# A change to a kernel

A Trainium2 kernel in raw Bass. Each change is traced through the code before it is run; then its result is given, and at the end why.

## The inputs

From the reference program:

~~~python
kernel_name = 'mk_recurrent_d1_jaxref_r8_4da4af'
~~~

The reference program's inputs, by name, type and shape:

~~~text
L0_attn_x: float32 [8, 512, 128]
L0_attn_Wkqv: float32 [4, 128, 384]
L0_attn_Wm1: float32 [4, 128, 256]
L0_attn_bm1: float32 [4, 256]
L0_attn_Wm2: float32 [4, 128, 128]
L0_attn_bm2: float32 [4, 128]
L0_attn_gn_g: float32 [4, 128]
L0_attn_gn_b: float32 [4, 128]
L0_attn_Wf1: float32 [4, 128, 256]
L0_attn_bf1: float32 [4, 256]
L0_attn_Wf2: float32 [4, 256, 128]
L0_attn_bf2: float32 [4, 128]
L0_attn_ln_g: float32 [4, 128]
L0_attn_ln_b: float32 [4, 128]
L0_ffn_gate_w: float32 [128, 8]
L0_ffn_w1: float32 [8, 128, 512]
L0_ffn_b1: float32 [8, 512]
L0_ffn_w2: float32 [8, 512, 128]
L0_ffn_b2: float32 [8, 128]
~~~

## The kernel

This version passes the check below. Parts that the changes do not touch are left out, as marked.

~~~python
import concourse.bass as bass
from concourse import mybir
from contextlib import ExitStack
def retention_moe_kernel(nc, x, Wkqv, Wm1, bm1, Wm2, bm2, gn_g, gn_b, Wf1, bf1, Wf2, bf2, ln_g, ln_b,
                         gate_w, w1, b1, w2, b2, row_floor, out):
    f32 = mybir.dt.float32
    f32r = mybir.dt.float32r
    i32 = mybir.dt.int32
    u32 = mybir.dt.uint32
    ALU = mybir.AluOpType
    ACT = mybir.ActivationFunctionType
    AX = mybir.AxisListType.X
    B, S, D = x.shape
    L = Wkqv.shape[0]
    E, FF = w1.shape[0], w1.shape[2]
    P = 128
    C = S // P
    KF = FF // P
    NT = B * C
    TOK = B * S
    SLOT_TILES = (TOK + E * (P - 1)) // P
# ... lines 22 to 32 left out
    with ctx:
        def sb(name, shape, dt=f32):
            return ctx.enter_context(nc.sbuf_tensor(name, shape, dt))
        def sem(name):
            return ctx.enter_context(nc.semaphore(name))
        pair = ctx.enter_context(nc.psum_tensor("pair", [P, 2, 512], f32))
        bank = {k: ctx.enter_context(nc.psum_tensor(f"bank{k}", [P, 512], f32)) for k in range(2, 8)}
        x_sb = sb("x_sb", [P, NT, D])
        xn = sb("xn", [P, NT, ROW])
        htok = sb("htok", [P, NT, H1])
        hT = sb("hT", [P, B, S])
        moe_w1 = sb("moe_w1", [P, E, FF + KF])
        moe_w2 = sb("moe_w2", [P, E, KF, D])
        moe_b2 = sb("moe_b2", [P, E, D])
# ... lines 47 to 59 left out
        before = sb("before", [P, P])
        ones = sb("ones", [P, 2 * P])
# ... lines 62 to 65 left out
        gate_sb = sb("gate_sb", [P, E])
# ... lines 67 to 87 left out
        x_st = sb("x_st", [P, NT, 6])
        x_mv = sb("x_mv", [P, NT, 2])
        x_ve = sb("x_ve", [P, NT])
        x_rs = sb("x_rs", [P, NT])
        x_nb = sb("x_nb", [P, NT])
# ... lines 93 to 117 left out
        b1_rows = sb("b1_rows", [E * KF, P])
        fill_info = sb("fill_info", [P, TILES, 2])
        TE = NT * E
        r_lg = sb("r_lg", [P, NT, E])
        r_a = sb("r_a", [P, NT, E])
        r_c = sb("r_c", [P, NT, E])
        r_oh = sb("r_oh", [P, NT, E])
        r_tot = sb("r_tot", [P, E, NT])
        r_cum = sb("r_cum", [P, E, NT])
        r_mx = sb("r_mx", [P, NT])
        r_ix = sb("r_ix", [P, NT])
        r_sum = sb("r_sum", [P, NT])
        weight = sb("weight", [P, NT])
        posf = sb("posf", [P, NT])
        pos = sb("pos", [P, NT], i32)
        iota_e = sb("iota_e", [P, E])
        tile_at = sb("tile_at", [P, TILES])
        filled = sb("filled", [P, NT])
        r_prev = sb("r_prev", [P, E])
        r_n = sb("r_n", [P, E])
        r_nt = sb("r_nt", [P, E])
        r_end = sb("r_end", [P, E])
        r_base = sb("r_base", [P, E])
        r_k = sb("r_k", [P, E, NT])
        r_te = sb("r_te", [P, TILES, E])
# ... lines 143 to 147 left out
        xtT = sb("xtT", [P, P])
        w1_t = [sb(f"w1_t{i}", [P, FF + KF]) for i in range(RING)]
        h_T = sb("h_T", [P, FF])
        y_tok = moe_w1[:, :, :].rearrange("p e f -> p (e f)")[:, 0:B * S].rearrange("p (b s) -> p b s", b=B)
        th_y = xn
        x_in = [sem(f"x_in{b}") for b in range(B)]
        kqv_in, m1_in, rows_in, gate_in, floor_in = sem("kqv_in"), sem("m1_in"), sem("rows_in"), sem("gate_in"), sem("floor_in")
        w2_in, f1_in, f2_in, ln_in = sem("w2_in"), sem("f1_in"), sem("f2_in"), sem("ln_in")
        experts_in, bias1_in = sem("experts_in"), sem("bias1_in")
        const_made = sem("const_made")
        fill_made, filled_out = sem("fill_made"), sem("filled_out")
        col_made, ids_made = sem("col_made"), sem("ids_made")
        ln_chain, ln_var, ln_rstd = sem("ln_chain"), sem("ln_var"), sem("ln_rstd")
        ln_shift = sem("ln_shift")
        x_chain, x_var, x_rstd, x_shift = sem("x_chain"), sem("x_var"), sem("x_rstd"), sem("x_shift")
        xn_last = sem("xn_last")
        xn_done, pe_xT, xT_done, pe_gate = sem("xn_done"), sem("pe_xT"), sem("xT_done"), sem("pe_gate")
        pe_wT, wT_done, pe_prod, prod_done = sem("pe_wT"), sem("wT_done"), sem("pe_prod"), sem("prod_done")
        pe_rows, rows_done, pe_fb, fb_done = sem("pe_rows"), sem("rows_done"), sem("pe_fb"), sem("fb_done")
# ... lines 167 to 172 stand in the diff
        pe_g, pe_a, pe_w2, pe_gn, pe_f1 = sem("pe_g"), sem("pe_a"), sem("pe_w2"), sem("pe_gn"), sem("pe_f1")
        pe_z, pe_zT = sem("pe_z"), sem("pe_zT")
        S_part, S_done, q_done, A_done = sem("S_part"), sem("S_done"), sem("q_done"), sem("A_done")
        u_chain, u_done, uT_done = sem("u_chain"), sem("u_done"), sem("uT_done")
        gg_done, th_done, gt_done, act_done = sem("gg_done"), sem("th_done"), sem("gt_done"), sem("act_done")
        gs_chain, gs_done = sem("gs_chain"), sem("gs_done")
        gn_chain, gn_var, gn_rstd, gn_affine = sem("gn_chain"), sem("gn_var"), sem("gn_rstd"), sem("gn_affine")
        gn_done, y_done, G_done = sem("gn_done"), sem("y_done"), sem("G_done")
        z_half, part_made = sem("z_half"), sem("part_made")
        uT_split, y_high, y_split = sem("uT_split"), sem("y_high"), sem("y_split")
        z_done, hg_done, htok_done, hT_done = sem("z_done"), sem("hg_done"), sem("htok_done"), sem("hT_done")
        xt_in = [sem(f"xt_in{i}") for i in range(RING)]
        yt_out = [sem(f"yt_out{i}") for i in range(RING)]
        info_in, yt_weighed = sem("info_in"), sem("yt_weighed")
        w1_in = [sem(f"w1_in{i}") for i in range(RING)]
        pe_xt, xtT_done, pe_h, h_done = sem("pe_xt"), sem("xtT_done"), sem("pe_h"), sem("h_done")
        pe_y, yt_done = sem("pe_y"), sem("yt_done")
        y_in = [sem(f"y_in{b}") for b in range(B)]
        weight_set, e_silu = sem("weight_set"), sem("e_silu")
# ... lines 192 to 212 left out
            return 2 * (PARTS.index((what, l)) + 1)
        EARLY, LATE = range(2)
        PLACES = [(s, place) for s in range(B - 1, LB) for place in (EARLY, LATE)
                  if not (place == EARLY and s in (B, B + 7, B + 14))][:TURNS]
        assert len(PLACES) == TURNS
        def turn(l, t, place):
            at_ = (l * B + t, place)
            return PLACES.index(at_) if at_ in PLACES else None
        def turns_before(l, t, place):
            return sum(p < (l * B + t, place) for p in PLACES)
        def turned(count):
            return min(count, TILES)
        def parted(l, t):
            return turn(l, t, EARLY) is not None and l > 0
        def parted_steps(l, t):
            return sum(parted(k // B, k % B) for k in range(l * B + t + 1))
        def halves(l, t):
            return (0, 1) if parted(l, t) else (1, 0)
        def z_bank(n, half=None):
# ... lines 232 to 237 stand in the diff
            return 4 * min(n, LAST - 1) + 2 * max(n - LAST + 1, 0) + count
        def late(n, k):
            return divmod(n + k, B)
        def ring(i):
            return i % RING
        def rounds(i):
            return i // RING
        LAST_LAYER = LB - B
        NO_TILES = PLACES[-1][0] + 1
        ENDING = LB - 3
        assert NO_TILES <= ENDING
        LAST = LB - 1
        ENDING_B = ENDING % B
        SILU = (0, 1, 2, 4, 5, 7, 6, 3)
        SCALED = (0, 1, 2, 3)
        WEIGHED = (("scale", 5), ("scale", 7), ("bias", 5), ("bias", 7), ("scale", 6), ("bias", 6), ("x", 6), ("x", 7))
        TWICE = B // 2
        HALF = S // 2
        @block.sync
        def _(sp):
# ... lines 258 to 282 left out
            sp.dma_start(slots[:, :, 0:H1],
                         fill.unsqueeze(1).broadcast_to([P, TILES, H1])).then_inc(filled_out, 16)
# ... lines 285 to 294 left out
            sp.wait_ge(scattered, 16 * NT)
# ... lines 296 to 298 left out
            def load_tile(j):
# ... lines 300 to 303 left out
                e = sp.value_load(tile_e[0:1, j:j + 1], min_val=0, max_val=E - 1)
# ... lines 305 to 328 left out
        @block.gpsimd
        def _(pool):
            pool.memset(ones[:, :], 1.0).then_inc(const_made, 1)
            pool.memset(half_neg[:, :], -0.5).then_inc(const_made, 1)
            pool.memset(mean_of[:, :], 1.0 / D).then_inc(const_made, 1)
            pool.memset(mean_all[:, :], 1.0 / (D * S)).then_inc(const_made, 1)
            pool.wait_ge(const_made, 1)
            pool.affine_select(out=ident[:, :], in_=ones[:, 0:P], compare_op=ALU.is_equal, fill=0.0, base=0,
                               pattern=[[-1, P]], channel_multiplier=1).then_inc(const_made, 1)
            pool.affine_select(out=causal[:, :], in_=ones[:, 0:P], compare_op=ALU.is_ge, fill=0.0, base=0,
                               pattern=[[1, P]], channel_multiplier=-1).then_inc(const_made, 1)
            pool.affine_select(out=before[:, :], in_=ones[:, 0:P], compare_op=ALU.is_gt, fill=0.0, base=0,
                               pattern=[[1, P]], channel_multiplier=-1).then_inc(const_made, 1)
            pool.memset(eps_sb[:, :], EPS).then_inc(const_late, 1)
            pool.memset(fill, 0.0).then_inc(fill_made, 1)
            pool.memset(fill_info[:, :, 1], 0.0).then_inc(fill_made, 1)
            pool.iota(fill_info[:, :, 0].bitcast(i32), pattern=[[P, TILES]], base=TOK, channel_multiplier=1)\
                .then_inc(fill_made, 1)
            pool.memset(xn[:, :, D:H1], 1.0).then_inc(col_made, 1)
# ... lines 348 to 353 stand in the diff
                      allow_small_or_imprecise_dtypes=True).then_inc(ids_made, 1)
            pool.iota(filled[:, :], pattern=[[P, NT]], base=0, channel_multiplier=0,
                      allow_small_or_imprecise_dtypes=True).then_inc(ids_made, 1)
            def ln_pow(k, b):
                pool.wait_ge(ln_var, k + 1)
                pool.tensor_tensor(ln_rs[:, b % 2, :], ln_ve[:, b % 2, :], half_neg[:, :], ALU.pow)\
                    .then_inc(ln_rstd, 1)
            pool.wait_ge(const_made, 7)
            for b in range(B):
                of_b = slice(b * C, (b + 1) * C)
                pool.wait_ge(x_var, b + 1)
                pool.tensor_tensor(x_rs[:, of_b], x_ve[:, of_b], half_neg[:, :], ALU.pow).then_inc(x_rstd, 1)
            pool.wait_ge(prod_done, L)
            parts = [0]
            def split(whole, high, low):
                pool.tensor_copy(high, whole).then_inc(part_made, 1)
                parts[0] += 1
                pool.wait_ge(part_made, parts[0])
                pool.tensor_tensor(low, whole, high, ALU.subtract).then_inc(part_made, 1)
                parts[0] += 1
                pool.wait_ge(part_made, parts[0])
            def split_w(l):
                split(w_whole[l], all_w[:, l, 0, :], all_w[:, l, 1, :])
            def split_f1(l):
                split(all_f1[:, l, :], f1_parts[:, l, 0, :], f1_parts[:, l, 1, :])
# ... lines 379 to 386 stand in the diff
                start = sum(sum(SCATTERS[k]) for k in SCATTERS if k < t) + sum(SCATTERS[t][:place])
                if start == 0 and SCATTERS[t][place]:
                    pool.wait_ge(slots_found, 1)
                    pool.wait_ge(filled_out, 32)
                    pool.wait_ge(weight_set, 1)
                for k in range(start, start + SCATTERS[t][place]):
                    pool.indirect_dma_start(x_slots[:, :], bass.IndirectOffsetOnAxis(ap=pos[:, k:k + 1], axis=0),
                                            xn[:, k, :], None).then_inc(scattered, 16)
            def scale(b):
                pool.wait_ge(e_silu, SILU.index(b) + 1)
                pool.wait_ge(htok_done, LB - B + b + 1)
                y = y_tok[:, b, :].rearrange("p (c d) -> p c d", c=C)
                pool.tensor_tensor(y, y, htok[:, b * C:(b + 1) * C, 0:D], ALU.mult).then_inc(e_mul, 1)
            def store(b):
                if b == 0:
                    pool.wait_ge(out_seeded, 16)
                if b < ENDING_B:
                    pool.wait_ge(e_mul, SCALED.index(b) + 1)
                else:
                    pool.wait_ge(dve_out, 1)
                pool.dma_start(out[b].rearrange("(c p) d -> p c d", p=P),
                               y_tok[:, b, :].rearrange("p (c d) -> p c d", d=D), accum_op=ALU.add)\
# ... lines 409 to 411 left out
            def weigh_scale(b):
                pool.wait_ge(scattered, 16 * NT)
                pool.wait_ge(e_silu, SILU.index(b) + 1)
                pool.tensor_tensor(g_twice, y_twice, all_lg[:, L - 1, :].unsqueeze(1).broadcast_to([P, C, D]), ALU.mult)\
                    .then_inc(p_gl, 1)
            def weigh_bias(b):
                pool.wait_ge(p_gl, 1)
                pool.tensor_tensor(y_twice, y_twice, all_lb[:, L - 1, :].unsqueeze(1).broadcast_to([P, C, D]), ALU.mult)\
                    .then_inc(p_gl, 1)
            def store_bias(b):
                pool.wait_ge(out_seeded, 16)
                pool.wait_ge(p_gl, 2)
                pool.dma_start(out[b].rearrange("(c p) d -> p c d", p=P), y_twice, accum_op=ALU.add).then_inc(bias_added, 16)
            def scale_rows(n):
# ... lines 426 to 428 left out
                pool.tensor_tensor(zhat[:, b % 2, :, :], zhat[:, b % 2, :, :], g_twice, ALU.mult).then_inc(p_gl, 1)
            def store_rows(n):
# ... lines 431 to 433 left out
                pool.dma_start(out[b].rearrange("(c p) d -> p c d", p=P), zhat[:, b % 2, :, :], accum_op=ALU.add)\
# ... lines 435 to 438 left out
            def rows_scale(n):
                b, li = n % B, n // B
                if n < LAST_LAYER:
                    pool.wait_ge(pe_zT, n + 1)
                else:
                    pool.wait_ge(z_done, n + 1)
                pool.tensor_tensor(zhat[:, b % 2, :, :], zhat[:, b % 2, :, :],
                                   all_lg[:, li, :].unsqueeze(1).broadcast_to([P, C, D]), ALU.mult)\
                    .then_inc(hg_done, 1)
            def rows_shift(n):
                b, li = n % B, n // B
                pool.wait_ge(hg_done, n + 1)
                pool.tensor_tensor(htok[:, b * C:(b + 1) * C, 0:D], zhat[:, b % 2, :, :],
                                   all_lb[:, li, :].unsqueeze(1).broadcast_to([P, C, D]), ALU.add)\
                    .then_inc(htok_done, 1)
            def step(l, t):
                first = l == 0
                s = l * B + t
                if s >= LAG:
                    rows_scale(s - LAG)
                    rows_shift(s - LAG)
# ... lines 460 to 465 stand in the diff
                        split_f1(k)
# ... lines 467 to 472 stand in the diff
                if first and t == B - 1:
                    split_f1(L - 1)
                scatter(l, t, 2)
            def tile_rows(l, t, place):
                j = turn(l, t, place)
                if j is None or j < TILE_LAG:
                    return
                i = j - TILE_LAG
                if i == 0:
                    pool.wait_ge(info_in, 16)
                pool.wait_ge(yt_done, i + 1)
                pool.tensor_scalar(yt[ring(i)][:, :], yt[ring(i)][:, :], slot_info[:, i, 1:2], None, ALU.mult)\
                    .then_inc(yt_weighed, 1)
                pool.wait_ge(yt_weighed, i + 1)
                pool.indirect_dma_start(y_rows[:, :],
                                        bass.IndirectOffsetOnAxis(ap=slot_info[:, i, 0:1].bitcast(i32), axis=0),
                                        yt[ring(i)][:, :], None).then_inc(yt_out[ring(i)], 16)
            def ending():
# ... lines 491 to 522 left out
        def _(act):
            act.dma_start(wkqv_sb, Wkqv.rearrange("l p f -> p l f")).then_inc(kqv_in, 16)
            for b in range(B + 1):
# ... lines 526 to 532 left out
                if b:
                    act.wait_ge(pe_xT, b)
                    act.activation(hT[:, b - 1, :], pair[:, (b - 1) % 2, :], ACT.Copy).then_inc(xT_done, 1)
                if 1 <= b <= L:
                    act.wait_ge(pe_wT, b)
                    need(act, pe_prod, b - 2)
                    act.activation(wT_sb[(b - 1) % 2], bank[2 + (b - 1) % 2][:, 0:3 * D], ACT.Copy)\
# ... lines 540 to 575 left out
            def table(of, k):
                act.activation(table_of[:, k:k + 1], ones[:, 0:1], of)
# ... lines 578 to 602 left out
            def affine(n):
# ... lines 604 to 606 left out
                act.activation(gn_sc[:, :], gn_rs[:, :], ACT.Copy, scale=all_par[:, L - 1, GN_G:GN_G + 1]).then_inc(gn_late, 1)
# ... lines 608 to 619 left out
            def u_high(n):
                act.wait_ge(pe_uT, n + 1)
                act.activation(uT_h[:, :], bank[2][:, :], ACT.Copy).then_inc(uT_done, 1)
            def u_whole(n):
                act.wait_ge(pe_uT, n + 1)
                act.activation(uT_sb[:, :], bank[2][:, :], ACT.Copy).then_inc(uT_done, 1)
            def queries(l, t):
                if w := at(l, t, 0, B, LB):
                    act.wait_ge(pe_q, w[0] + 1)
                    act.activation(q_sb[:, :], pair[:, 0, :], ACT.Copy).then_inc(q_done, 1)
# ... lines 630 to 638 left out
                    n = w[0]
                    act.wait_ge(gn_affine, n + 1)
                    act.activation(y_sb[:, n % 2, :], bank[6][:, :], ACT.Identity, bias=gn_bi[:, :],
                                   scale=gn_sc[:, :]).then_inc(gn_done, 1)
            def step(l, t):
                first = l == 0
                s = l * B + t
                if not first or t < 2:
                    queries(l, t)
                if parted(l, t):
                    w = at(l, t, 2, B, LB)
                    act.wait_ge(y_done, w[0] + 1)
                    act.activation(y_h[:, :], y_sb[:, w[0] % 2, :], ACT.Copy).then_inc(y_high, 1)
                if not parted(l, t):
                    gate(l, t)
                layernorm(l, t)
                tile_gelu(late_turn_before(l, t))
                if parted(l, t):
                    gate(l, t)
# ... lines 658 to 663 stand in the diff
                if w and w[0] < LAST_LAYER:
                    n, b, li = w
                    act.wait_ge(pe_zT, n + 1)
                    act.activation(hT[:, b, :], bank[7][:, :], ACT.Identity, bias=all_par[:, li, LN_B:LN_B + 1],
                                   scale=all_par[:, li, LN_G:LN_G + 1]).then_inc(hT_done, 1)
                if s == NO_TILES:
                    silu(0)
                if s == NO_TILES:
# ... lines 672 to 677 stand in the diff
                if first and 1 <= t < B - 1:
                    queries(l, t + 1)
                residual(l, t)
                if turn(l + (t + 1) // B, (t + 1) % B, EARLY) is not None:
                    tile_gelu(turn(l, t, LATE))
            def ending():
                queries(*late(30, 0))
                residual(*late(28, 1))
                gate(*late(29, 1))
                table(ACT.Gelu, 0)
                gelu(*late(28, 2))
                table(ACT.Silu, 1)
                silu(4)
                silu(5)
                queries(*late(31, 0))
                u_whole(30)
                silu(7)
                silu(6)
                group_sums(29, L - 1)
# ... lines 697 to 722 left out
        def _(dve):
# ... lines 724 to 728 left out
            def ln_moments(k):
# ... lines 730 to 735 left out
                dve.tensor_scalar(ln_ve[:, b, :], ln_mv[:, b, :, 1], EPS, None, ALU.add)\
# ... lines 737 to 749 left out
            def ln_shifts(k, b):
                dve.wait_ge(ln_rstd, k + 1)
                dve.scalar_tensor_tensor(ln_nb[:, b % 2, :], ln_mv[:, b % 2, :, 0], -1.0, ln_rs[:, b % 2, :],
                                         ALU.mult, ALU.mult).then_inc(ln_shift, 1)
# ... lines 754 to 765 left out
            for b in range(B + 1):
# ... lines 767 to 772 left out
                if b:
                    dve.wait_ge(x_rstd, b)
                    dve.scalar_tensor_tensor(x_nb[:, of_last], x_mv[:, of_last, 0], -1.0, x_rs[:, of_last],
                                             ALU.mult, ALU.mult).then_inc(x_shift, 1)
# ... lines 777 to 781 left out
                if b:
                    k = b * C - 1
                    dve.wait_ge(x_shift, b)
                    dve.tensor_scalar(xn[:, k, 0:D], x_sb[:, k, :], x_rs[:, k:k + 1], x_nb[:, k:k + 1],
                                      ALU.mult, ALU.add).then_inc(xn_last, 1)
                if b < B:
                    dve.wait_ge(x_chain, chained)
                    dve.tensor_scalar(x_ve[:, of_b], x_mv[:, of_b, 1], EPS, None, ALU.add).then_inc(x_var, 1)
                if 4 <= b < 4 + L:
                    products(b - 4)
            dve.wait_ge(pe_rows, 1)
            dve.tensor_copy(rowsT[:, :], bank[6][:, 0:NROWS]).then_inc(rows_done, 1)
            dve.wait_ge(rows_done, 1)
            dve.tensor_scalar(all_par[:, :, GATE_B], bm1T[:, :, 1], 0.5, None, ALU.mult)
            dve.tensor_copy(all_par[:, :, VAL_B], bm1T[:, :, 0])
            dve.tensor_copy(all_par[:, :, W2_B], rowsT[:, R_BM2:R_BM2 + L])
            dve.tensor_copy(all_par[:, :, GN_G], rowsT[:, R_GG:R_GG + L])
            dve.tensor_tensor(all_par[:, :, GN_B], rowsT[:, R_GB:R_GB + L], rowsT[:, R_BF2:R_BF2 + L], ALU.add)
            dve.tensor_copy(all_par[:, :, LN_G], rowsT[:, R_LG:R_LG + L])
            dve.tensor_copy(all_par[:, :, LN_B], rowsT[:, R_LB:R_LB + L]).then_inc(par_done, 1)
            def gelu_bias():
                dve.wait_ge(pe_fb, 1)
                dve.tensor_tensor(all_par[:, :, F_B:F_B + 2], bf1T, bank[7][:, 0:2 * L]
                                  .rearrange("p (l k) -> p l k", k=2), ALU.subtract)
                dve.tensor_copy(moe_w1[:, :, FF:FF + KF], bank[7][:, 2 * L:2 * L + E * KF]
                                .rearrange("p (e k) -> p e k", k=KF)).then_inc(fb_done, 1)
            done = [0]
            def chain(inst):
# ... lines 810 to 858 stand in the diff
                chain(dve.tensor_tensor(r_te[:, :, :], tile_at[:, :].unsqueeze(2).broadcast_to([P, TILES, E]),
                                        r_end[:, :].unsqueeze(1).broadcast_to([P, TILES, E]), ALU.is_ge))
                chain(dve.tensor_reduce(tile_ef[:, :], r_te[:, :, :], AX, ALU.add))
                dve.tensor_scalar(tile_e[:, :], tile_ef[:, :], float(E - 1), None, ALU.min).then_inc(route_done, 1)
            u_pair = pair[:, :, 0:2 * H1].rearrange("p k (c w) -> p k c w", c=2)
            def tokens(v, b):
                return v[:, b * C:(b + 1) * C, 0:D]
            def weigh(what, b):
                g, y = tokens(th_y, b), y_tok[:, b, :].rearrange("p (c d) -> p c d", c=C)
                k = WEIGHED.index((what, b))
                if k == 0:
                    dve.wait_ge(scattered, 16 * NT)
                if what == "scale":
                    dve.wait_ge(e_silu, SILU.index(b) + 1)
                    dve.tensor_tensor(g, y, all_lg[:, L - 1, :].unsqueeze(1).broadcast_to([P, C, D]), ALU.mult)\
                        .then_inc(e_gl, 1)
                if what == "bias":
                    dve.wait_ge(e_gl, WEIGHED.index(("scale", b)) + 1)
                    dve.tensor_tensor(y, y, all_lb[:, L - 1, :].unsqueeze(1).broadcast_to([P, C, D]), ALU.mult)\
                        .then_inc(e_gl, 1)
                if what == "x":
                    dve.wait_ge(e_gl, WEIGHED.index(("bias", b)) + 1)
                    dve.tensor_tensor(y, y, x_sb[:, b * C:(b + 1) * C, :], ALU.add).then_inc(e_gl, 1)
            def centre(n, chunks=range(C)):
# ... lines 883 to 887 left out
                for c in chunks:
                    last = dve.scalar_tensor_tensor(g[:, c, :], z_bank(n, c // 2)[:, c * D:(c + 1) * D],
                                                    ln_mv[:, b % 2, c, 0:1], g[:, c, :], ALU.subtract, ALU.mult)
                last.then_inc(e_t, 1)
            def finish(n, centred, chunks=range(C)):
# ... lines 893 to 901 left out
                for c in chunks:
                    last = dve.scalar_tensor_tensor(y[:, c, :], g[:, c, :], ln_rs[:, b % 2, c:c + 1], y[:, c, :],
                                                    ALU.mult, ALU.add)
                last.then_inc(dve_out, 1)
            def state_sums(n):
                dve.wait_ge(pe_S, n + 1)
                dve.tensor_copy(S_sb[:, 0, :], pair[:, 1, 0:H1]).then_inc(S_part, 1)
                for c in range(1, C - 1):
                    dve.wait_ge(S_part, n * (C - 2) + c)
                    dve.tensor_tensor(S_sb[:, c, :], pair[:, 1, c * H1:(c + 1) * H1], S_sb[:, c - 1, :], ALU.add)\
                        .then_inc(S_part if c < C - 2 else S_done, 1)
            def mask(n):
                dve.wait_ge(pe_A, n + 1)
                dve.tensor_tensor(A_sb[:, :, :], pair[:, 0, :].rearrange("p (c i) -> p c i", c=C),
                                  causal[:, :].unsqueeze(1).broadcast_to([P, C, P]), ALU.mult).then_inc(A_done, 1)
            def gate_tanh(n):
                dve.wait_ge(gg_done, n + 1)
                dve.wait_ge(th_done, n + 1)
                dve.scalar_tensor_tensor(gg_sb[:, :], th_sb[:, :], 1.0, gg_sb[:, :], ALU.add, ALU.mult)\
                    .then_inc(gt_done, 1)
            def gated(n):
# ... lines 923 to 929 left out
                dve.scalar_tensor_tensor(gg_sb[:, :], bank[2][:, :], all_par[:, n // B, VAL_B:VAL_B + 1],
                                         gg_sb[:, :] if n < LAST - 1 else th_sb[:, :],
                                         ALU.add, ALU.mult).then_inc(act_done, 1)
            def normalise_u(n):
# ... lines 934 to 940 left out
                dve.scalar_tensor_tensor(two(rs2), row_sum, -1.0, two(rs1), ALU.mult, ALU.max)\
# ... lines 942 to 945 left out
                dve.tensor_tensor(u_sb[:, :, :].rearrange("p (k c) d -> p k c d", k=2), u_pair[:, :, :, 0:D],
                                  rs3[:, :].rearrange("p (k c) -> p k c", k=2).unsqueeze(3)
                                  .broadcast_to([P, 2, C // 2, D]), ALU.mult).then_inc(u_done, 1)
# ... lines 949 to 955 left out
            def group_mean(n, k):
# ... lines 957 to 959 left out
                dve.tensor_tensor(gs[:, 0:1], gs_mv[:, 0:1], all_par[:, n // B, W2_B:W2_B + 1], ALU.add)\
                    .then_inc(gs_chain, 1)
                dve.wait_ge(gs_chain, k + 3)
                dve.scalar_tensor_tensor(gs[:, 1:2], gs[:, 0:1], gs[:, 0:1], gs_mv[:, 1:2], ALU.mult, ALU.add)\
# ... lines 964 to 974 left out
            def last_y(half):
                part = slice(half * HALF, (half + 1) * HALF)
                dve.wait_ge(gn_done, LAST + half + 1)
                dve.scalar_tensor_tensor(y_sb[:, LAST % 2, part], pair[:, half, 0:HALF], gn_sc[:, :],
                                         y_sb[:, LAST % 2, part], ALU.mult, ALU.add).then_inc(y_done, 1)
            def late_y(n):
                dve.wait_ge(gn_done, n + 1)
                dve.scalar_tensor_tensor(y_sb[:, n % 2, :], bank[6][:, :], gn_sc[:, :], y_sb[:, n % 2, :],
                                         ALU.mult, ALU.add).then_inc(y_done, 1)
            def split_u(l, t):
                if w := at(l, t, 0, B, LB):
                    dve.wait_ge(uT_done, w[0] + 1)
                    dve.tensor_tensor(uT_l[:, :], bank[2][:, :], uT_h[:, :], ALU.subtract).then_inc(uT_split, 1)
            def gn_moments(l, t):
                if w := at(l, t, 1, B, LB):
                    n, b, _ = w
                    dve.wait_ge(pe_gn, n + 1)
                    dve.tensor_copy(gn_m[:, 0:2], means_bank(n)[:, 0:2]).then_inc(gn_chain, 1)
                    dve.wait_ge(gn_chain, gn_steps(n, 1))
                    dve.scalar_tensor_tensor(gn_nv[:, :], gn_m[:, 0:1], gn_m[:, 0:1], gn_m[:, 1:2],
                                             ALU.mult, ALU.subtract).then_inc(gn_chain, 1)
                    dve.wait_ge(gn_chain, gn_steps(n, 2))
                    dve.tensor_scalar(gn_ve[:, :], gn_nv[:, :], -1.0, EPS, ALU.mult, ALU.add).then_inc(gn_var, 1)
            def step(l, t):
                first = l == 0
                s = l * B + t
                state_sums(s)
                tile_out(l, t, EARLY)
                if parted(l, t):
# ... lines 1004 to 1021 stand in the diff
                    group_sums(s - 1)
# ... lines 1023 to 1046 stand in the diff
                gn_moments(*late(28, 1))
                split_u(*late(29, 0))
                gn_shift(*late(28, 1))
                z_stats(*late(27, 2))
                y_residual(*late(28, 1))
                state_sums(30)
                mask(30)
                z_moments(*late(27, 2))
                gate_tanh(29)
                normalise_u(30)
                gated(29)
                z_hat(*late(27, 2))
                weigh("scale", 5)
                state_sums(31)
                weigh("scale", 7)
                mask(31)
                weigh("bias", 5)
                weigh("bias", 7)
                gn_moments(*late(29, 1))
# ... lines 1066 to 1074 left out
                gn_moments(*late(30, 1))
# ... lines 1076 to 1084 left out
                gn_moments(*late(31, 1))
# ... lines 1086 to 1110 left out
            def gn_shift(l, t):
                if w := at(l, t, 1, B, LB):
                    n, b, li = w
                    dve.wait_ge(gn_rstd, n + 1)
                    dve.tensor_tensor(gn_sc[:, :], gn_rs[:, :], all_par[:, li, GN_G:GN_G + 1], ALU.mult)\
                        .then_inc(gn_chain, 1)
                    dve.tensor_tensor(gn_d[:, :], all_par[:, li, W2_B:W2_B + 1], gn_m[:, 0:1], ALU.subtract)\
                        .then_inc(gn_chain, 1)
                    dve.wait_ge(gn_chain, gn_steps(n + 1, 0))
                    dve.scalar_tensor_tensor(gn_bi[:, :], gn_d[:, :], gn_sc[:, :], all_par[:, li, GN_B:GN_B + 1],
                                             ALU.mult, ALU.add).then_inc(gn_affine, 1)
            def y_residual(l, t):
                if w := at(l, t, 1, B, LB):
                    n, b, _ = w
                    dve.wait_ge(gn_done, n + 1)
                    dve.tensor_tensor(y_sb[:, n % 2, :], y_sb[:, n % 2, :], hT[:, b, :], ALU.add).then_inc(y_done, 1)
            def z_hat(l, t):
                if w := at(l, t, 2, B, LB):
# ... lines 1129 to 1132 left out
                    for c in range(C // 2):
                        last = dve.tensor_scalar(zhat[:, b % 2, c, :], bank[7][:, c * D:(c + 1) * D],
                                                 ln_rs[:, b % 2, c:c + 1], ln_nb[:, b % 2, c:c + 1], ALU.mult, ALU.add)
                    last.then_inc(z_half, 1)
            def tile_out(l, t, place_):
# ... lines 1138 to 1144 left out
                dve.tensor_tensor(yt[ring(i)][:, :], bank[5][:, 0:D], bias, ALU.add).then_inc(yt_done, 1)
            def tile_expert(l, t, place_):
                j = turn(l, t, place_)
                if j is not None and j >= TILE_LAG:
                    i = j - TILE_LAG
                    loaded[place_] = dve.value_load(tile_e[0:1, i:i + 1], min_val=0, max_val=E - 1)
# ... lines 1151 to 1159 left out
        def _(pe):
# ... lines 1161 to 1174 left out
            def logits(b):
                pe.wait_ge(xT_done, b + 1)
                for c in range(C):
                    k = b * C + c
                    last = mm(bank[7][:, k * E:(k + 1) * E], hT[:, b, c * P:(c + 1) * P], gate_sb[:, :],
                              start=True, stop=True)
                last.then_inc(pe_gate, 1)
            def keep_warm(count, dst=bank[6]):
                for _ in range(count):
                    mm(dst[:, 0:2 * P], ident[:, :], ones[:, :], start=True, stop=True)
# ... lines 1185 to 1213 left out
            def tile_expert(l, t, place):
                j = turn(l, t, place)
                if j is not None and j >= TILE_LAG:
                    i = j - TILE_LAG
                    loaded[place] = pe.value_load(tile_e[0:1, i:i + 1], min_val=0, max_val=E - 1)
# ... lines 1219 to 1403 left out
                   start=True, stop=True).then_inc(pe_w2, 1)
            def step(l, t):
                first = l == 0
                start = first and t == 0
                s = l * B + t
                tile_expert(l, t, EARLY)
                tile_expert(l, t, LATE)
                item_ready(s)
                states(s)
                query(s)
                if start:
                    logits(L)
                if s:
                    parts_gate(s - 1)
                    parts_value(s - 1)
                n2 = l * B + t - 2
                tile_back(l, t, EARLY)
                scores(s)
# ... lines 1422 to 1428 stand in the diff
                if not first:
                    tile_front(l, t, EARLY, n2 * 2)
                if parted(l, t):
                    zhat_by_feature(l, t)
                gelu_first(l, t, 0)
                gelu_first(l, t, 1)
                if not parted(l, t):
                    zhat_by_feature(l, t)
                outputs(s)
                if start:
                    logits(L + 2)
                    logits(L + 3)
                if s:
# ... lines 1442 to 1447 stand in the diff
                                  rowsT[:, R_BF2 + i // 2:R_BF2 + i // 2 + 1], start=True, stop=True)
                    pe.wait_ge(bias1_in, 16)
                    pe.transpose(bank[7][:, 2 * L:2 * L + E * KF], b1_rows[:, :], ident[0:E * KF, 0:E * KF])\
                        .then_inc(pe_fb, 1)
                tile_back(l, t, LATE)
                if first:
                    tile_front(l, t, EARLY, n2 * 2 + 2)
                for stage in ((gelu_second, means, u_by_feature) if first and 2 <= t < B - 1 else
                              (gelu_second, u_by_feature, means) if s >= NO_TILES else
                              (u_by_feature, gelu_second, means)):
                    stage(l, t)
                tile_front(l, t, LATE, n2 * 2 + 2)
                if l == 0 and t == B - 2:
                    pe.wait_ge(route_done, 1)
            def ending():
                item_ready(30)
                query(30)
                states(30)
# ... lines 1466 to 1518 left out
    B, S, D = inputs['L0_attn_x'].shape
# ... lines 1520 to 1526 left out
~~~

## The check

Each version is built for the chip and then run in the instruction-level simulator with its race detector on. The run must end, and the outputs must be finite and agree with the reference within bounds. A version can fail by a data race, a semaphore race, a deadlock, NaN or inf, wrong values, a read of memory that it has not written, or a refusal by the build. The simulator fills memory that was never written with NaN and refuses most reads of bytes that still belong to an earlier tile. The race detector takes semaphore waits and drains, with what follows from them, as order. Queue order serves between TensorE's matmuls and transposes, except in the row-tile case below; on another engine it does not order a compute instruction's write after an earlier compute instruction's read, whatever the distance. It also counts as data races, when nothing orders them, two engines on one PSUM bank and 32-partition quadrant, reads included; two matmuls from different row tiles of one tiling mode into one bank and quadrant; and two Pool instructions in which different Q7 cores both read or both write the same 16 partitions, the cores being counted from each operand's start partition. A wait on an engine's compute instruction covers its earlier compute instructions. Most reads of SBUF or PSUM bytes last written under another tensor's name are refused, padding included.

## Change 1, to the kernel above

~~~diff
--- before.py
+++ after.py
@@ -167,6 +167,10 @@
         par_done = sem("par_done")
         r_step, r_exp, pe_prefix, route_done = sem("r_step"), sem("r_exp"), sem("pe_prefix"), sem("route_done")
         slots_found = sem("slots_found")
+        logits_out, r_top, r_pool, r_pick = sem("logits_out"), sem("r_top"), sem("r_pool"), sem("r_pick")
+        chosen, totals_out, r_ran, r_counted = sem("chosen"), sem("totals_out"), sem("r_ran"), sem("r_counted")
+        r_based, r_offset, r_ranked = sem("r_based"), sem("r_offset"), sem("r_ranked")
+        r_own, r_zero = sem("r_own"), sem("r_zero")
         r_shift = sem("r_shift")
         scattered = sem("scattered")
         pe_S, pe_q, pe_A, pe_u, pe_uT = sem("pe_S"), sem("pe_q"), sem("pe_A"), sem("pe_u"), sem("pe_uT")
@@ -232,6 +236,12 @@
             return bank[(6 if half == 0 else 3) if n == LAST else {LAST - 1: 2}.get(n, 7)]
         def means_bank(n):
             return bank[5 if n == NO_TILES else 3]
+        def over_e(v):
+            return v.unsqueeze(2).broadcast_to([P, NT, E])
+        def over_t(v):
+            return v.unsqueeze(1).broadcast_to([P, NT, E])
+        prefix = bank[5][:, 0:TE].rearrange("p (t e) -> p t e", e=E)
+        total = bank[5][:, TE:2 * TE].rearrange("p (t e) -> p t e", e=E)
         def f1_bank(n, k):
             return bank[5 if n >= NO_TILES - 1 and k == 0 else 3 + k]
         def gn_steps(n, count):
@@ -348,6 +358,7 @@
             pool.memset(htok[:, :, D:H1], 1.0).then_inc(col_made, 1)
             pool.iota(xn[:, :, H1].bitcast(i32), pattern=[[P, NT]],
                       base=0, channel_multiplier=1).then_inc(ids_made, 1)
+            pool.memset(r_prev[:, 0:1], 0.0).then_inc(r_zero, 1)
             pool.iota(iota_e[:, :], pattern=[[1, E]], base=-E, channel_multiplier=0,
                       allow_small_or_imprecise_dtypes=True).then_inc(ids_made, 1)
             pool.iota(tile_at[:, :], pattern=[[1, TILES]], base=0, channel_multiplier=0,
@@ -379,8 +390,29 @@
             split_w(0)
             pool.wait_ge(f1_in, 16)
             pool.wait_ge(ln_in, 32)
-            SCATTERS = {2: (0, 2, 4), 3: (2, 1, 4), 4: (2, 1, 4), 5: (2, 1, 4), 6: (2, 1, 2)}
+            SCATTERS = {2: (4, 2, 3), 3: (1, 2, 3), 4: (1, 2, 3), 5: (1, 2, 3), 6: (1, 2, 2)}
             assert sum(map(sum, SCATTERS.values())) == NT
+            def choose_expert():
+                pool.wait_ge(ids_made, 4)
+                pool.wait_ge(r_top, 1)
+                pool.tensor_tensor(r_oh[:, :, :], r_oh[:, :, :], over_t(iota_e[:, :]), ALU.mult).then_inc(r_pick, 1)
+                pool.wait_ge(logits_out, 1)
+                pool.tensor_tensor(r_c[:, :, :], r_lg[:, :, :], over_e(r_mx[:, :]), ALU.subtract).then_inc(r_shift, 1)
+            def count_tokens():
+                pool.wait_ge(r_zero, 1)
+                pool.wait_ge(r_ran, 1)
+                pool.tensor_copy(r_prev[:, 1:E], r_cum[:, 0:E - 1, NT - 1]).then_inc(r_pool, 1)
+                pool.wait_ge(r_pool, 1)
+                pool.tensor_tensor(r_n[:, :], r_cum[:, :, NT - 1], r_prev[:, :], ALU.subtract).then_inc(r_counted, 1)
+                pool.wait_ge(r_shift, 1)
+                pool.tensor_tensor(r_lg[:, :, :], r_cum[:, :, :].rearrange("p e t -> p t e"),
+                                   r_tot[:, :, :].rearrange("p e t -> p t e"), ALU.subtract).then_inc(r_pool, 1)
+            def offsets():
+                pool.wait_ge(r_based, 1)
+                pool.wait_ge(r_pool, 2)
+                pool.tensor_tensor(r_lg[:, :, :], r_lg[:, :, :], over_t(r_base[:, :]), ALU.add).then_inc(r_offset, 1)
+                pool.wait_ge(r_ranked, 1)
+                pool.tensor_tensor(r_lg[:, :, :], r_lg[:, :, :], r_oh[:, :, :], ALU.mult).then_inc(r_own, 1)
             def scatter(l, t, place):
                 if not (l == 0 and t in SCATTERS):
                     return
@@ -460,6 +492,10 @@
                 if s == NO_TILES:
                     return
                 tile_rows(l, t, EARLY)
+                if first and t == 0:
+                    choose_expert()
+                if first and t == 1:
+                    count_tokens()
                 scatter(l, t, 0)
                 if first and t == B - 1:
                     for k in range(1, L - 1):
@@ -467,6 +503,8 @@
                 tile_rows(l, t, LATE)
                 if s >= 1:
                     gn_pow(s - 1)
+                if first and t == 1:
+                    offsets()
                 scatter(l, t, 1)
                 if s >= 2:
                     ln_pow(s - 2, s % B)
@@ -658,6 +696,8 @@
                 if first and t == 1:
                     act.wait_ge(r_shift, 1)
                     act.activation(r_a[:, :, :], r_c[:, :, :], ACT.Exp).then_inc(r_exp, 1)
+                    act.wait_ge(pe_prefix, 1)
+                    act.activation(r_tot[:, :, :], total.rearrange("p t e -> p e t"), ACT.Copy).then_inc(totals_out, 1)
                 tile_gelu(turn(l, t, EARLY))
                 gelu(l, t)
                 w = at(l, t, 3, B, LB)
@@ -672,6 +712,10 @@
                     group_sums(s - 1, (s - 1) // B)
                     silu(1)
                 u_high(s)
+                if first and t == 0:
+                    act.wait_ge(r_top, 1)
+                    act.activation(r_lg[:, :, :].rearrange("p t e -> p (t e)"), bank[7][:, 0:TE], ACT.Copy)\
+                        .then_inc(logits_out, 1)
                 if s == NO_TILES:
                     silu(2)
                     return
@@ -810,49 +854,41 @@
                 inst.then_inc(r_step, 1)
                 done[0] += 1
                 dve.wait_ge(r_step, done[0])
-            def over_e(v):
-                return v.unsqueeze(2).broadcast_to([P, NT, E])
-            def over_t(v):
-                return v.unsqueeze(1).broadcast_to([P, NT, E])
-            def shift_logits():
+            def top_logit():
+                dve.wait_ge(pe_gate, B)
                 dve.wait_ge(ids_made, 4)
-                dve.wait_ge(pe_gate, B)
-                chain(dve.tensor_copy(r_lg[:, :, :].rearrange("p t e -> p (t e)"), bank[7][:, 0:TE]))
-                chain(dve.tensor_reduce(r_mx[:, :], r_lg[:, :, :], AX, ALU.max))
-                dve.tensor_tensor(r_c[:, :, :], r_lg[:, :, :], over_e(r_mx[:, :]), ALU.subtract).then_inc(r_shift, 1)
-            def choose_expert():
-                chain(dve.tensor_tensor(r_oh[:, :, :], r_lg[:, :, :], over_e(r_mx[:, :]), ALU.is_equal))
-                chain(dve.tensor_tensor(r_lg[:, :, :], r_oh[:, :, :], over_t(iota_e[:, :]), ALU.mult))
-                chain(dve.tensor_reduce(r_ix[:, :], r_lg[:, :, :], AX, ALU.min))
+                logit = bank[7][:, 0:TE].rearrange("p (t e) -> p t e", e=E)
+                chain(dve.tensor_reduce(r_mx[:, :], logit, AX, ALU.max))
+                dve.tensor_tensor(r_oh[:, :, :], logit, over_e(r_mx[:, :]), ALU.is_equal).then_inc(r_top, 1)
+            def first_expert():
+                dve.wait_ge(r_pick, 1)
+                chain(dve.tensor_reduce(r_ix[:, :], r_oh[:, :, :], AX, ALU.min))
                 dve.tensor_tensor(r_oh[:, :, :], over_t(iota_e[:, :]), over_e(r_ix[:, :]), ALU.is_equal)\
-                    .then_inc(r_shift, 1)
+                    .then_inc(chosen, 1)
             def expert_weight():
                 dve.wait_ge(r_exp, 1)
                 chain(dve.tensor_reduce(r_sum[:, :], r_a[:, :, :], AX, ALU.add))
                 chain(dve.reciprocal(weight[:, :], r_sum[:, :]))
                 dve.tensor_copy(xn[:, :, H1 + 1], weight[:, :]).then_inc(weight_set, 1)
-            prefix = bank[5][:, 0:TE].rearrange("p (t e) -> p t e", e=E)
-            total = bank[5][:, TE:2 * TE].rearrange("p (t e) -> p t e", e=E)
-            def count_tokens():
-                dve.wait_ge(pe_prefix, 1)
-                chain(dve.tensor_copy(r_tot[:, :, :], total.rearrange("p t e -> p e t")))
-                chain(dve.tensor_tensor_scan(r_cum[:, :, :].rearrange("p e t -> p (e t)"), ones[:, 0:TE],
-                                             r_tot[:, :, :].rearrange("p e t -> p (e t)"), 0.0, ALU.mult, ALU.add))
-                chain(dve.memset(r_prev[:, :], 0.0))
-                chain(dve.tensor_copy(r_prev[:, 1:E], r_cum[:, 0:E - 1, NT - 1]))
-                chain(dve.tensor_tensor(r_n[:, :], r_cum[:, :, NT - 1], r_prev[:, :], ALU.subtract))
+            def running_count():
+                dve.wait_ge(totals_out, 1)
+                dve.tensor_tensor_scan(r_cum[:, :, :].rearrange("p e t -> p (e t)"), ones[:, 0:TE],
+                                       r_tot[:, :, :].rearrange("p e t -> p (e t)"), 0.0, ALU.mult, ALU.add)\
+                    .then_inc(r_ran, 1)
             def count_tiles():
+                dve.wait_ge(r_counted, 1)
                 chain(dve.tensor_tensor(r_k[:, :, :], r_n[:, :].unsqueeze(2).broadcast_to([P, E, NT]),
                                         filled[:, :].unsqueeze(1).broadcast_to([P, E, NT]), ALU.is_gt))
                 chain(dve.tensor_reduce(r_nt[:, :], r_k[:, :, :], AX, ALU.add))
                 chain(dve.tensor_tensor_scan(r_end[:, :], ones[:, 0:E], r_nt[:, :], 0.0, ALU.mult, ALU.add))
                 chain(dve.tensor_tensor(r_base[:, :], r_end[:, :], r_nt[:, :], ALU.subtract))
-                chain(dve.scalar_tensor_tensor(r_base[:, :], r_base[:, :], float(P), r_prev[:, :], ALU.mult, ALU.subtract))
+                dve.scalar_tensor_tensor(r_base[:, :], r_base[:, :], float(P), r_prev[:, :], ALU.mult, ALU.subtract)\
+                    .then_inc(r_based, 1)
+            def add_rank():
+                dve.wait_ge(r_offset, 1)
+                dve.tensor_tensor(r_lg[:, :, :], r_lg[:, :, :], prefix, ALU.add).then_inc(r_ranked, 1)
             def find_slots():
-                chain(dve.tensor_tensor(r_lg[:, :, :], r_cum[:, :, :].rearrange("p e t -> p t e"), total, ALU.subtract))
-                chain(dve.tensor_tensor(r_lg[:, :, :], r_lg[:, :, :], prefix, ALU.add))
-                chain(dve.tensor_tensor(r_lg[:, :, :], r_lg[:, :, :], over_t(r_base[:, :]), ALU.add))
-                chain(dve.tensor_tensor(r_lg[:, :, :], r_lg[:, :, :], r_oh[:, :, :], ALU.mult))
+                dve.wait_ge(r_own, 1)
                 chain(dve.tensor_reduce(posf[:, :], r_lg[:, :, :], AX, ALU.add))
                 dve.tensor_copy(pos[:, :], posf[:, :]).then_inc(slots_found, 1)
             def find_experts():
@@ -1004,18 +1040,21 @@
                     dve.wait_ge(y_high, parted_steps(l, t))
                     dve.tensor_tensor(y_l[:, :], y_sb[:, (l * B + t - 2) % 2, :], y_h[:, :], ALU.subtract).then_inc(y_split, 1)
                 if first and t == 1:
-                    choose_expert()
-                if first and t == 2:
-                    count_tiles()
+                    first_expert()
                 mask(s)
                 if s:
                     gate_tanh(s - 1)
+                if first and t == 2:
+                    add_rank()
                 if not first:
                     tile_in(l, t, EARLY)
                 if s:
                     gated(s - 1)
                 if first and t == 1:
                     expert_weight()
+                    running_count()
+                if first and t == 2:
+                    find_slots()
                 tile_expert(l, t, LATE)
                 normalise_u(s)
                 if 1 <= s < NO_TILES:
@@ -1023,24 +1062,23 @@
                 if first:
                     tile_in(l, t, EARLY)
                 if first and t == 0:
-                    shift_logits()
+                    top_logit()
                 if first and t == 1:
                     gelu_bias()
-                    count_tokens()
-                if first and t == 2:
-                    find_slots()
-                if first and t == 3:
-                    find_experts()
                 tile_out(l, t, LATE)
                 if s == NO_TILES:
                     return
-                for stage in (gn_moments, split_u) if first and 2 <= t < B - 1 else (split_u, gn_moments):
+                for stage in (gn_moments, split_u) if first and 1 <= t < B - 1 else (split_u, gn_moments):
                     stage(l, t)
                 z_stats(l, t)
                 gn_shift(l, t)
                 z_moments(l, t)
                 tile_in(l, t, LATE)
+                if first and t == 1:
+                    count_tiles()
                 y_residual(l, t)
+                if first and t == 2:
+                    find_experts()
                 tile_expert(l + (t + 1) // B, (t + 1) % B, EARLY)
                 z_hat(l, t)
             def ending():
@@ -1422,7 +1460,7 @@
                 if start:
                     logits(L + 1)
                 if first and t == 1:
-                    pe.wait_ge(r_shift, 2)
+                    pe.wait_ge(chosen, 1)
                     oh = r_oh[:, :, :].rearrange("p t e -> p (t e)")
                     mm(bank[5][:, 0:TE], before[:, :], oh, start=True, stop=True)
                     mm(bank[5][:, TE:2 * TE], ones[:, 0:P], oh, start=True, stop=True).then_inc(pe_prefix, 1)
@@ -1442,6 +1480,7 @@
                     second_weight(s - 1)
                 if first and t == 1:
                     pe.wait_ge(rows_done, 1)
+                    pe.wait_ge(logits_out, 1)
                     pe.wait_ge(f1_in, 16)
                     for i in range(2 * L):
                         last = mm(bank[7][:, i:i + 1], all_f1[:, i // 2, i % 2 * D:(i % 2 + 1) * D],
~~~

### Trace

1. The diff, hunk by hunk.
   - Fifteen semaphores are added (`logits_out` … `r_zero`).
   - `over_e`, `over_t`, `prefix` and `total` (bank 5, columns 0:TE and TE:2TE) move to the outer scope.
   - Pool adds a memset of `r_prev[:, 0:1]`.
   - Pool gets `choose_expert` (step 0), `count_tokens` and `offsets` (step 1), and new `SCATTERS` counts.
   - ACT copies `total` to `r_tot` in step 1, and bank 7 to `r_lg` in step 0.
   - DVE gets `top_logit`, `first_expert`, `running_count`, `add_rank`, moved calls, and gn_moments before split_u at t=1.
   - PE waits on `chosen` instead of `r_shift` 2, and on `logits_out` before writing bank 7.

2. Sizes. `SILU` and `SCATTERS` fit B=8, and `bank[5][:, TE:2 * TE]` fits 512 columns when TE=256 (NT=32, E=8). The new scatters total 9+6+6+6+5 = 32; the old ones 6+7+7+7+5 = 32. `start` sums earlier steps and earlier places, so k runs 0..3, 4..5, 6..8, 9, and so on to 31, each once. No SBUF tensor is added.

3. Logits in bank 7. DVE waits `pe_gate` B, reduces PSUM into `r_mx`, waits through `chain`, then compares PSUM with an SBUF broadcast and increments `r_top`. That is one PSUM input, which is legal. ACT waits `r_top` 1 before reading bank 7, so the ACT and DVE reads do not overlap. Can PE overwrite bank 7 early? The printed bank 7 write in step 1 comes after `pe.wait_ge(chosen, 1)` (covers DVE) and `pe.wait_ge(logits_out, 1)` (covers ACT). `second_weight(0)` and `outputs(1)` stand before the second wait; their bodies are left out. Printed readers take the second-weight result from `bank[6]` and outputs from `pair`. The z stages on bank 7 begin at lag 2. Nothing printed writes bank 7 there.

4. `r_oh`. DVE writes it; Pool waits `r_top` and multiplies in place with `iota_e`, after `ids_made` 4 (xn, iota_e, tile_at, filled; the inserted memset uses `r_zero`, so the count stays 4). DVE waits `r_pick`, reduces min into `r_ix` and chains, then rewrites `r_oh`. The chain closes the write after read. `iota_e` runs -8..-1, so the minimum picks the first maximum, as before.

5. `r_lg` and `r_c`. ACT writes `r_lg`; Pool waits `logits_out`, and writes `r_c` with `r_shift`. Pool reads `r_mx`, whose writer is covered by `r_top`. ACT's `Exp` waits `r_shift` 1. Pool later overwrites `r_lg` in `count_tokens`. Could that meet its own earlier read? The Trainium skill's Pool page says consecutive Pool instructions are no barrier, but `pool.wait_ge(r_shift, 1)` precedes the write.

6. Prefix counts. PE writes both halves of bank 5 after `chosen`. ACT waits `pe_prefix` and copies `total` transposed into `r_tot`. DVE waits `totals_out`, scans, increments `r_ran`. DVE's later read of `prefix` in `add_rank` waits `r_offset`, which follows `r_based`, `r_counted`, `r_ran` and `totals_out`, so the ACT read of that bank is long finished. Per the Trainium skill's PSUM page even reads of one bank by two engines collide; this chain keeps them apart. Next bank 5 tile work is at s = B-1 = 7, behind `route_done`, which follows both reads.

7. `r_prev`. Column 0 is the Pool memset, waited by `r_zero`; columns 1:E are copied after `r_ran`. The subtraction waits `r_pool` 1. DVE waits `r_counted`, which covers both writes. `r_pool` 2 comes from the next instruction; the wait for 1 precedes it, so each count has one meaning.

8. Offsets. Pool waits `r_based` and `r_pool` 2 and adds `r_base` in place; DVE waits `r_offset`, adds `prefix` (one PSUM input), increments `r_ranked`; Pool waits it and multiplies by `r_oh`; DVE waits `r_own`, reduces, and copies to `pos`. The sum is (cum - total) + base + prefix, the same as the old order up to reassociation of small integers, exact in fp32. `r_base` in place follows a chain wait.

9. Deadlock, step 0. PE issues all logits before `u_by_feature(0)`. DVE `top_logit` needs those and `ids_made` 4, and ACT waits `r_top` after `u_high(0)`. DVE `split_u(0)` needs `uT_done`, incremented before ACT's wait. Pool waits `r_top` then `logits_out`. No cycle.

10. Deadlock, step 1. DVE: state_sums(1), first_expert (needs Pool step 0), mask(1), gate_tanh(0), gated(0), expert_weight (ACT Exp), running_count (ACT copy). ACT reaches the copy after gate and layernorm, which also preceded the Exp that DVE awaited here before the change. It then needs `pe_prefix`; PE needs `chosen`, already given. Pool `count_tokens` needs `r_ran`, then gn_pow(0).
    DVE gn_moments(0) needs `pe_gn` 1: PE runs u_by_feature(1), gelu_second, means(0). Would means wait on split_u(1)? Printed consumers of `uT_split` are not shown, but u(1) feeds parts_gate(1) in step 2, and group_sums(0) has already run. ACT's u_high(1) depends on `pe_uT` alone. DVE then does split_u(1), gn_shift(0) with gn_rstd 1 from Pool before `offsets`, and count_tiles, whose `r_counted` was given earlier.

11. Deadlock, steps 1 to 2. Pool blocks in `offsets` until `r_ranked`, which DVE gives in step 2 after mask(2) and gate_tanh(1). Does anything before that need later Pool work? y_residual(0) needs ACT after `gn_affine`, already available; mask(2) needs scores(2) and queries(2), which ACT issues in step 1; gate_tanh(1) needs gate(1). The next Pool products are gn_pow(1) and ln_pow(0), used later in DVE step 2. find_slots waits `r_own`, which Pool gives with nothing further blocking. Pool's first scatter then waits `slots_found`, `filled_out` 32 and `weight_set`, all given before DVE needs gn_pow(1).

12. Scatter sources. `pos` is covered by `slots_found`, which also covers DVE's writes of `xn`; Pool's id column is covered by its own `ids_made` 4 wait. `weight_set` covers the last column.

13. Removed chains. Did they order unrelated DVE work? Layers without routing run the same stages with no `r_step` waits, so those stages carry their own. `find_experts` reads `r_end`, waited by its chain in `count_tiles`; `route_done` still arrives before PE's wait at t = B-2.

14. Remaining: ACT Copy of fp32 from PSUM into SBUF is legal; no Pool operand is PSUM (`r_cum`, `r_tot`, `r_lg`, `r_oh` are SBUF). The total number of semaphores cannot be formed from the printed part.

15. No fault is found. The riskiest access is ACT's new read of bank 7 against PE's bias matmuls, closed by `pe.wait_ge(logits_out, 1)`; the riskiest wait is Pool's `r_ranked` in step 1, closed by step 11. The forecast is a pass, with residual doubt in the left-out bodies of `second_weight` and `means`.

Verdict before the run: it passes the check (chance of passing: 84 in 100).

### Result

The version passed the check. It also gave the right result on a Trainium2 chip.

## Why change 1 passed

A near version failed with a data race:

~~~text
PsumBankConflict: PSUM bank conflict (core 0): DVE READ(bank7) and the earlier Activation READ(bank7) both use PSUM bank 7, partitions 0-31, and nothing orders them: the earlier instruction is Activation instruction #39 and engine DVE is only synchronized with Activation instructions through #38.
Prior Instruction I-1612 : ACT Activation wait:S[pe_gate]>=8 out=[dt.float32@r_lg_set:[[256, 128], [1, 256]]] in=[dt.float32@bank7_set:[[512, 128], [1, 256]], 0, 1, 0] func=ActivationFunctionType.Copy  update:S[logits_out]++1
[cut]
~~~

From that version to this one:

~~~diff
--- before.py
+++ after.py
@@ -395,7 +395,7 @@
             def choose_expert():
                 pool.wait_ge(ids_made, 4)
-                pool.wait_ge(logits_out, 1)
                 pool.wait_ge(r_top, 1)
                 pool.tensor_tensor(r_oh[:, :, :], r_oh[:, :, :], over_t(iota_e[:, :]), ALU.mult).then_inc(r_pick, 1)
+                pool.wait_ge(logits_out, 1)
                 pool.tensor_tensor(r_c[:, :, :], r_lg[:, :, :], over_e(r_mx[:, :]), ALU.subtract).then_inc(r_shift, 1)
             def count_tokens():
@@ -712,9 +712,9 @@
                     group_sums(s - 1, (s - 1) // B)
                     silu(1)
+                u_high(s)
                 if first and t == 0:
-                    act.wait_ge(pe_gate, B)
+                    act.wait_ge(r_top, 1)
                     act.activation(r_lg[:, :, :].rearrange("p t e -> p (t e)"), bank[7][:, 0:TE], ACT.Copy)\
                         .then_inc(logits_out, 1)
-                u_high(s)
                 if s == NO_TILES:
                     silu(2)
@@ -1481,4 +1481,5 @@
                 if first and t == 1:
                     pe.wait_ge(rows_done, 1)
+                    pe.wait_ge(logits_out, 1)
                     pe.wait_ge(f1_in, 16)
                     for i in range(2 * L):
~~~

The easiest place to break is bank 7 in step 0. `top_logit` on DVE reads it twice, in `tensor_reduce` and in the `is_equal` compare, and ACT copies the same columns to `r_lg`. The rule, from the check and the PSUM skill page, is that two engines on one bank and quadrant conflict even when both only read.

In the near version ACT waited only on `act.wait_ge(pe_gate, B)`, the condition DVE waits on too, so the two readers could overlap. The message names that ACT copy, `I-1612`, instruction #39, with DVE synchronized only through #38. The DVE line is cut, so it is likely one of `top_logit`'s two reads. Here `act.wait_ge(r_top, 1)` starts the copy after the compare, and the chain before the compare covers the reduce.

Two further edits belong to the same handover. `choose_expert` now waits on `logits_out` only before `r_c`, so `r_pick`, and with it `chosen`, no longer implies that ACT has finished reading. `pe.wait_ge(logits_out, 1)` supplies that order before PE's bias matmuls overwrite bank 7. The present version without this PE wait was not run; the near version lacked it too, but there `chosen` still followed `logits_out` through `r_pick`.

The message's rule and the skill page agree. The present version also gave the right result on the chip.

The trace in hindsight. The forecast was right. Step 3 decided it: it ordered the ACT copy after both DVE reads through `r_top`, and PE's later write after `logits_out`.

Step 1 is false in "Fifteen semaphores are added": the diff adds 13, four on the first line, four on the second, three on the third and two on the fourth.

The other numbers hold on recount, including both `SCATTERS` sums of 32 and TE = 256.

Steps 3, 10 and 14 rested partly on left-out lines: the bodies of `second_weight` and `outputs`, the consumers of `uT_split`, and the total of semaphores. The pass settles for the checker that none of these blocks the build, hangs or conflicts.

To carry over. When a PSUM read moves to another engine while the old engine still reads that bank, check that one reader waits on the other's completion, since a shared wait on the producer orders neither. When a wait is then moved later, check that each engine that overwrites the bank still waits for the new reader.
